# A change to a kernel

A Trainium2 kernel in raw Bass. Each change is traced through the code before it is run; then its result is given, and at the end why.

## The inputs

From the reference program:

~~~python
kernel_name = 'mk_perceiver_d4_seqx_r4_d57b8e'
~~~

The reference program's inputs, by name, type and shape:

~~~text
x: float32 [1, 128, 256]
ctx_1024: float32 [1, 12544, 256]
fside_SxS2_0: float32 [128, 12544]
fside_BxS2_0: float32 [1, 12544]
mask_BxS2_ik0: int32 [1, 12544]
mask_Bx1x1xS2_fk0: float32 [1, 1, 1, 12544]
L0_xattn_q_w: float32 [256, 256]
L0_xattn_q_b: float32 [256]
L0_xattn_k_w: float32 [256, 256]
L0_xattn_k_b: float32 [256]
L0_xattn_v_w: float32 [256, 256]
L0_xattn_v_b: float32 [256]
L0_attn_Wq: float32 [256, 256]
L0_attn_bq: float32 [256]
L0_attn_Wk: float32 [256, 256]
L0_attn_bk: float32 [256]
L0_attn_Wv: float32 [256, 256]
L0_attn_bv: float32 [256]
L0_ffn_Wg: float32 [256, 16]
L0_ffn_bg: float32 [16]
L0_ffn_w1: float32 [16, 256, 256]
L0_ffn_b1: float32 [16, 1]
L0_ffn_w2: float32 [16, 256, 256]
L0_ffn_b2: float32 [16, 1]
L0_ffn_w3: float32 [16, 256, 256]
L0_ffn_b3: float32 [16, 1]
L1_xattn_Wk: float32 [256, 256]
L1_xattn_bk: float32 [256]
L1_xattn_Wv: float32 [256, 256]
L1_xattn_bv: float32 [256]
L1_xattn_Wq: float32 [256, 256]
L1_xattn_bq: float32 [256]
L1_xattn_Wo: float32 [256, 256]
L1_xattn_bo: float32 [256]
L1_attn_Wq: float32 [256, 256]
L1_attn_Wk: float32 [256, 256]
L1_attn_Wv: float32 [256, 256]
L1_attn_Wb: float32 [256, 4]
L1_attn_conv_q_w: float32 [256, 4]
L1_attn_conv_k_w: float32 [256, 4]
L1_attn_conv_v_w: float32 [256, 4]
L1_attn_ms_w3: float32 [256, 3]
L1_attn_ms_w15: float32 [256, 15]
L1_attn_ms_w31: float32 [256, 31]
L1_attn_kernel_mix_w: float32 [192, 64]
L1_attn_channel_mixer_w: float32 [256, 256]
L1_attn_fusion_w1: float32 [268, 512]
L1_attn_fusion_b1: float32 [512]
L1_attn_fusion_w2: float32 [512, 12]
L1_attn_fusion_b2: float32 [12]
L1_attn_o_norm_w: float32 [64]
L1_attn_Wo: float32 [256, 256]
L1_ffn_gate_w: float32 [256, 8]
L1_ffn_w1: float32 [8, 256, 512]
L1_ffn_b1: float32 [8, 512]
L1_ffn_ln1_g: float32 [8, 512]
L1_ffn_ln1_b: float32 [8, 512]
L1_ffn_w2: float32 [8, 512, 256]
L1_ffn_b2: float32 [8, 256]
L1_ffn_ln_g: float32 [256]
L1_ffn_ln_b: float32 [256]
L2_xattn_wq: float32 [256, 256]
L2_xattn_bq: float32 [256]
L2_xattn_wk: float32 [256, 256]
L2_xattn_bk: float32 [256]
L2_xattn_wv: float32 [256, 256]
L2_xattn_bv: float32 [256]
L2_xattn_wo: float32 [256, 256]
L2_xattn_bo: float32 [256]
L2_attn_W: float32 [256, 768]
L2_ffn_w1: float32 [256, 1024]
L2_ffn_b1: float32 [1024]
L2_ffn_w2: float32 [1024, 256]
L2_ffn_b2: float32 [256]
L3_xattn_Wq: float32 [256, 256]
L3_xattn_bq: float32 [256]
L3_xattn_Wk: float32 [256, 256]
L3_xattn_bk: float32 [256]
L3_xattn_Wv: float32 [256, 256]
L3_xattn_bv: float32 [256]
L3_xattn_Wo: float32 [256, 256]
L3_xattn_bo: float32 [256]
L3_attn_ln_w: float32 [256]
L3_attn_ln_b: float32 [256]
L3_attn_w_qkv: float32 [768, 256]
L3_attn_w_out: float32 [256, 256]
L3_ffn_centroids: float32 [8, 256]
L3_ffn_ln_g: float32 [8, 256]
L3_ffn_ln_b: float32 [8, 256]
L3_ffn_w1: float32 [8, 1024, 256]
L3_ffn_b1: float32 [8, 1024]
L3_ffn_w2: float32 [8, 256, 1024]
L3_ffn_b2: float32 [8, 256]
~~~

## The kernel

This version passes the check below. Parts that the changes do not touch are left out, as marked.

~~~python
from contextlib import ExitStack
import numpy as np
import concourse.bass as bass
from concourse import mybir
F32 = mybir.dt.float32
I32 = mybir.dt.int32
F32R = mybir.dt.float32r
ALU = mybir.AluOpType
ACT = mybir.ActivationFunctionType
AX = mybir.AxisListType.X
P = 128
D = 256
DC = D // P
NKEYS = 12544
HX = 16
HD = D // HX
HPC = P // HD
BIG = 1e30
class Module:
    def __init__(self, nc, name):
        self.nc, self.name, self.stack, self.sems = nc, name, ExitStack(), {}
    def sb(self, name, shape, dtype=F32):
        return self.stack.enter_context(self.nc.sbuf_tensor(f"{self.name}_{name}", shape, dtype))
    def ps(self, name, shape=(P, 512), dtype=F32):
        return self.stack.enter_context(self.nc.psum_tensor(f"{self.name}_{name}", list(shape), dtype))
    def sem(self, name):
        if name not in self.sems:
            self.sems[name] = self.nc.alloc_semaphore(f"{self.name}_{name}")
        return self.sems[name]
    def end(self):
        self.nc.clear_and_free_semaphores(list(self.sems.values()))
        self.nc.all_engine_barrier()
        self.stack.close()
KB = 512
NBLK = NKEYS // KB
TAIL = NKEYS - NBLK * KB
S_RING = 4
T_RING = 2
P_RING = 8
PT_RING = 8
PROJECT_STEPS = (2, 4, 10, 14)
PROJ_COPY_STEPS = (3, 5, 12, 15)
OT_COPY_STEP = 6
ADD_STEP = 9
TURN_LAG = 3
COPY_LAG = 2
OUT_STEP = 8
DRAIN = 10
VW = 32
DVE_COPIES = (1,)
def cross_attention(nc, st, name, w, mask_kind):
    m = Module(nc, name)
    sb, ps, sem = m.sb, m.ps, m.sem
    x, ident = st["x"], st["ident"]
    has_wo = "wo" in w
    xn = sb("xn", [P, D])
    stats = sb("stats", [P, 6])
# ... lines 58 to 73 left out
    v = sb("v", [P, 2, KB // P, HX, VW])
    raw = sb("raw", [P, 2, KB], I32 if mask_kind == "int" else F32) if mask_kind else None
    pad = sb("pad", [P, 2, KB]) if mask_kind == "two" else None
    mask = sb("mask", [P, 2, KB]) if mask_kind else None
    block_max = sb("block_max", [P, HX])
    neg_max = sb("neg_max", [P, 2, HX])
    max_step = sb("max_step", [P, HX])
    alpha = sb("alpha", [P, HX])
# ... lines 82 to 91 left out
    HIGH, LOW = 0, 1
    PRODUCTS = ((HIGH, HIGH), (LOW, HIGH), (HIGH, LOW))
    SLOT = 2 * HD
    ROWS = len(PRODUCTS) * SLOT
    STACKED = len(PRODUCTS) * (P // SLOT) * 16
    LAST = NBLK
    keys = lambda b: TAIL if isinstance(b, int) and b == LAST else KB
    def loads(b, odd):
        return b // 2 + 1 if isinstance(b, int) else (b - odd) // 2 + 1
    def in_register(eng, value):
        return value if isinstance(value, int) else eng.to_reg(value)
    def lagging(b, odd, step, lag):
        h = step - lag
        if h >= 0:
            return (b, odd, h) if h < HX else None
        return None if isinstance(b, int) and b == 0 or h < -HX else (b - 1, 1 - odd, h + HX)
    def over_blocks(eng, body, peeled=0):
        body(0, 0)
        body(1, 1)
        with eng.Fori(1, (NBLK - peeled) // 2) as pair:
            body(pair * 2, 0)
            body(pair * 2 + 1, 1)
        for b in range(NBLK - peeled, LAST + 1):
            body(b, b % 2)
    def copied(h):
        return "probT_copied_dve" if h % 4 in DVE_COPIES else "probT_copied_act"
    def copies(b, h):
        mine = [i for i in range(HX) if copied(i) == copied(h)]
        return b * len(mine) + len([i for i in mine if i <= h]) if h >= 0 else \
            b * len(mine) - len([i for i in mine if i - HX > h])
    def copy_turned(e, copy, b, odd, h):
        nk = keys(b)
        e.wait_ge(sem("turned"), b * HX + h + 1)
        if not (isinstance(b, int) and b == 0 and h < PT_RING):
            e.wait_ge(sem("valued"), b * 4 + h // 4 - 1)
        copy(probT[:, h % PT_RING, 0:nk], p_t[h % T_RING][:, 0:nk]).then_inc(sem(copied(h)), 1)
    with nc.Block() as block:
        @block.sync
        def _(e):
# ... lines 131 to 140 left out
            def load(b, odd):
                nk = keys(b)
                late = not (isinstance(b, int) and b < 2)
                if late:
                    e.wait_ge(sem("ctx_split"), b - 1)
                e.dma_start(ctx[:, odd, :, 0:nk], ctx_dram[:, :, bass.ds(b * KB, nk)]).then_inc(sem(f"ctx_loaded_{odd}"), 16)
                if mask_kind:
                    if late:
                        e.wait_ge(sem("mask_made"), b - 1)
                    src = w["mask"]
                    if mask_kind == "two":
                        e.dma_start(raw[:, odd, 0:nk], src[:, bass.ds(b * KB, nk)]).then_inc(sem(f"mask_loaded_{odd}"), 16)
                        e.dma_start(pad[:, odd, 0:nk], w["pad"][:, bass.ds(b * KB, nk)].broadcast_to([P, nk])).then_inc(sem(f"mask_loaded_{odd}"), 16)
                    else:
                        e.dma_start(raw[:, odd, 0:nk], src[:, bass.ds(b * KB, nk)].broadcast_to([P, nk])).then_inc(sem(f"mask_loaded_{odd}"), 16)
            def stack(dst, src, signal):
                for slot, part in enumerate(src):
                    for pair in range(P // SLOT):
                        rows = slice(pair * SLOT, (pair + 1) * SLOT)
                        e.dma_start(dst(slice(slot * SLOT, (slot + 1) * SLOT), pair), part(rows, pair)).then_inc(signal, 16)
            def stack_k(b, odd):
                nk = keys(b)
                split, used = in_register(e, b * 4 + 2), in_register(e, (b - 1) * HX)
                e.wait_ge(sem("proj_copied"), split)
                if not (isinstance(b, int) and b < 2):
                    e.wait_ge(sem("scored"), used)
                stack(lambda slot, pair: k_stack[slot, odd, pair::P // SLOT, 0:nk].bitcast(F32),
                      [lambda rows, pair, kp=kp: kT[rows, odd, kp, :, 0:nk].bitcast(F32) for _, kp in PRODUCTS],
                      sem(f"k_stacked_{odd}"))
            def body(b, odd):
                if not (isinstance(b, int) and b + 2 > LAST):
                    load(b + 2, odd)
                if not (isinstance(b, int) and b == LAST):
                    stack_k(b + 1, 1 - odd)
            load(0, 0)
# ... lines 176 to 184 left out
        def _(e):
# ... lines 186 to 188 left out
            def split_ctx(b, odd):
                nk = keys(b)
                e.wait_ge(sem(f"ctx_loaded_{odd}"), loads(b, odd) * 16)
                if not (isinstance(b, int) and b < 2):
                    used = in_register(e, (b - 1) * 4)
                    e.wait_ge(sem("v_ones"), 1)
                    e.wait_ge(sem("projected"), used)
                high, low = ctx_part[:, odd, HIGH, :, 0:nk], ctx_part[:, odd, LOW, :, 0:nk]
                e.tensor_copy(high, ctx[:, odd, :, 0:nk]).then_inc(sem("ctx_high"), 1)
                e.wait_ge(sem("ctx_high"), b + 1)
                e.tensor_tensor(low, ctx[:, odd, :, 0:nk], high.bitcast(F32), ALU.subtract).then_inc(sem("ctx_split"), 1)
            def make_mask(b, odd):
                nk = keys(b)
                e.wait_ge(sem(f"mask_loaded_{odd}"), loads(b, odd) * (32 if mask_kind == "two" else 16))
                if not (isinstance(b, int) and b < 2):
                    used = in_register(e, (b - 1) * HX)
                    e.wait_ge(sem("v_ones"), 1)
                    e.wait_ge(sem("maxed"), used)
                r, q = raw[:, odd, 0:nk], mask[:, odd, 0:nk]
                if mask_kind == "int":
                    i = e.tensor_scalar(q, r, 0.0, -BIG, ALU.is_gt, ALU.mult)
                elif mask_kind == "float":
                    i = e.tensor_scalar(q, r, -1e9, None, ALU.mult)
                else:
                    i = e.tensor_tensor(q, r, pad[:, odd, 0:nk], ALU.add)
                i.then_inc(sem("mask_made"), 1)
            def body(b, odd):
                if not (isinstance(b, int) and b == LAST):
                    split_ctx(b + 1, 1 - odd)
                if mask_kind:
                    make_mask(b, odd)
            split_ctx(0, 0)
            over_blocks(e, body)
        @block.tensor
        def _(e):
            e.wait_ge(sem("normed"), 1)
            for c in range(DC):
                i = e.transpose(p_t[0][:, c * P:(c + 1) * P], xn[:, c * P:(c + 1) * P], ident[:])
            i.then_inc(sem("xn_turned"), 1)
            def project(b, odd, part):
                nk = keys(b)
                if part == 0:
                    e.wait_ge(sem("ctx_split"), b + 1)
                if not (isinstance(b, int) and b == 0 and part == 0):
                    e.wait_ge(sem("proj_copied"), b * 4 + part)
                if part == 2 and not (isinstance(b, int) and b < 2):
                    e.wait_ge(sem("added"), b - 1)
                steps = [(a, c, c == 0 and a == PRODUCTS[0], c == DC - 1 and a == PRODUCTS[-1])
                         for a in PRODUCTS for c in range(DC)]
                if part < 2:
                    for (wp, cp), c, start, stop in steps:
                        i = e.matmul(p_proj[:, 0:nk], wk_part[:, wp, c, part * P:(part + 1) * P],
                                     ctx_part[:, odd, cp, c, 0:nk], start=start, stop=stop)
                if part >= 2:
                    for t in range(2):
                        k0 = ((part - 2) * 2 + t) * P
                        if k0 < nk:
                            for (wp, cp), c, start, stop in steps:
                                i = e.matmul(p_proj[:, t * D:(t + 1) * D], ctx_part[:, odd, cp, c, k0:k0 + P],
                                             wv_part[:, wp, c, :], start=start, stop=stop)
                i.then_inc(sem("projected"), 1)
            def scores(b, odd, h):
                nk = keys(b)
                if not (isinstance(b, int) and b == 0 and h < S_RING):
                    e.wait_ge(sem("exped"), b * HX + h - S_RING + 1)
                e.matmul(p_s[h % S_RING][:, 0:nk], q_stack[0:ROWS, h, :], k_stack[0:ROWS, odd, h // 2, 0:nk],
                         start=True, stop=True).then_inc(sem("scored"), 1)
            def turn(b, odd, h):
                nk = keys(b)
                e.wait_ge(sem("exped"), b * HX + h + 1)
                if not (isinstance(b, int) and b == 0 and h < T_RING):
                    e.wait_ge(sem(copied(h - T_RING)), copies(b, h - T_RING))
                for t in range(nk // P):
                    i = e.transpose(p_t[h % T_RING][:, t * P:(t + 1) * P], prob[:, h % P_RING, t * P:(t + 1) * P], ident[:])
                i.then_inc(sem("turned"), 1)
            def values(b, odd, g):
                nk = keys(b)
                if g == 0:
                    e.wait_ge(sem("proj_copied"), (b + 1) * 4)
                if g == 0 and not (isinstance(b, int) and b == 0):
                    e.wait_ge(sem("oT_copied"), b)
                for s in range(4):
                    if s in (max(DVE_COPIES), 3):
                        e.wait_ge(sem(copied(4 * g + s)), copies(b, 4 * g + s))
                for t in range(nk // P):
                    for s in range(4):
                        h = 4 * g + s
                        i = e.matmul(p_oT[VW * s:VW * s + VW, g * P:(g + 1) * P], v[:, odd, t, h, :],
                                     probT[:, h % PT_RING, t * P:(t + 1) * P], start=t == 0, stop=t == nk // P - 1)
                i.then_inc(sem("valued"), 1)
            def turn_out(b, projected):
                e.wait_ge(sem("oT_copied"), b + 1)
                e.wait_ge(sem("proj_copied"), projected)
                if not (isinstance(b, int) and b == 0):
                    e.wait_ge(sem("added"), b)
                for g in range(4):
                    i = e.transpose(p_proj[:, g * P:(g + 1) * P], oT[:, g, :], ident[:])
                i.then_inc(sem("o_turned"), 1)
            def behind(b, odd, step):
                at = lagging(b, odd, step, TURN_LAG)
                if at:
                    turn(*at)
                if step % 4 == 1:
                    at = lagging(b, odd, step, 9)
                    if at:
                        values(at[0], at[1], at[2] // 4)
                if step % HX == OUT_STEP:
                    at = lagging(b, odd, step, HX + OUT_STEP)
                    if at:
                        turn_out(at[0], 4 * NBLK + 4 if step > HX or isinstance(b, int) and b == LAST else 4 * b + 6)
            def body(b, odd):
                last = isinstance(b, int) and b == LAST
                for h in range(HX):
                    if h == 0:
                        e.wait_ge(sem(f"k_stacked_{odd}"), loads(b, odd) * STACKED)
                    scores(b, odd, h)
                    behind(b, odd, h)
                    if h in PROJECT_STEPS and not last:
                        project(b + 1, 1 - odd, PROJECT_STEPS.index(h))
            e.wait_ge(sem("q_weights"), 32)
            e.wait_ge(sem("xnT_copied"), 1)
            for oc in range(DC):
                for c in range(DC):
                    i = e.matmul(p_t[1][:, oc * P:(oc + 1) * P], wq[:, c, oc * P:(oc + 1) * P], xnT[:, c, :],
                                 start=c == 0, stop=c == DC - 1)
            i.then_inc(sem("q_made"), 1)
            e.wait_ge(sem("kv_split"), 2)
            for part in range(4):
                project(0, 0, part)
            e.wait_ge(sem("q_stacked"), STACKED)
            over_blocks(e, body)
            for step in range(HX, HX + DRAIN):
                behind(LAST, LAST % 2, step)
            if has_wo:
                e.wait_ge(sem("o_final"), 1)
# ... lines 324 to 332 left out
        def _(e):
            e.wait_ge(sem("stats"), 2)
            e.activation(rstd[:, 0:1], rstd[:, 1:2], ACT.Sqrt).then_inc(sem("root"), 1)
            def copy_proj(b, odd, part):
                nk = keys(b)
                e.wait_ge(sem("projected"), b * 4 + part + 1)
                if part < 2:
                    e.activation(kT[:, odd, HIGH, part, 0:nk], p_proj[:, 0:nk], ACT.Identity,
                                 bias=bias_k[:, part:part + 1]).then_inc(sem("k_high"), 1)
                    return
                else:
                    t0 = (part - 2) * 2
                    nt = min(2, max(nk // P - t0, 0))
                    if nt:
                        i = e.activation(v[:, odd, t0:t0 + nt, :, 0:HD],
                                         p_proj[:, 0:nt * D].rearrange("p (t h d) -> p t h d", t=nt, h=HX), ACT.Copy)
                    else:
                        i = e.nop()
                i.then_inc(sem("proj_copied"), 1)
            def body(b, odd):
                first, last = isinstance(b, int) and b == 0, isinstance(b, int) and b == LAST
                nk = keys(b)
                for h in range(HX):
                    e.wait_ge(sem("maxed"), b * HX + h + 1)
                    if not (first and h < P_RING):
                        e.wait_ge(sem("turned"), b * HX + h - P_RING + 1)
                    e.activation(prob[:, h % P_RING, 0:nk], p_s[h % S_RING][:, 0:nk], ACT.Exp,
                                 bias=neg_max[:, odd, h:h + 1]).then_inc(sem("exped"), 1)
                    if h in PROJ_COPY_STEPS and not last:
                        copy_proj(b + 1, 1 - odd, PROJ_COPY_STEPS.index(h))
                    behind(b, odd, h)
            def behind(b, odd, step):
                if step % HX == 2:
                    at = lagging(b, odd, step, HX + 2)
                    if at:
                        rise(at[0])
                at = lagging(b, odd, step, COPY_LAG)
                if at and at[2] % 4 not in DVE_COPIES:
                    copy_turned(e, e.copy, *at)
            def rise(b):
                e.wait_ge(sem("stepped"), b + 1)
                if not (isinstance(b, int) and b == 0):
                    e.wait_ge(sem("scaled"), b)
                e.activation(alpha[:], max_step[:], ACT.Exp).then_inc(sem("alpha"), 1)
# ... lines 377 to 382 left out
            over_blocks(e, body)
            for step in range(HX, HX + DRAIN):
                behind(LAST, LAST % 2, step)
        @block.vector
        def _(e):
            e.bn_stats(stats[:], x[:]).then_inc(sem("bn"), 1)
            e.memset(acc[:], 0.0).then_inc(sem("acc_zero"), 1)
            e.memset(neg_max[:], BIG).then_inc(sem("acc_zero"), 1)
            e.wait_ge(sem("bn"), 1)
            e.bn_aggr(mean_var[:], stats[:]).then_inc(sem("stats"), 1)
# ... lines 393 to 399 left out
            e.tensor_copy(xnT[:].rearrange("p c n -> p (c n)"), p_t[0][:, 0:D]).then_inc(sem("xnT_copied"), 1)
            def k_low(b, odd, part):
                nk = keys(b)
                e.wait_ge(sem("k_high"), b * 2 + part + 1)
                e.scalar_tensor_tensor(kT[:, odd, LOW, part, 0:nk], p_proj[:, 0:nk], bias_k[:, part:part + 1],
                                       kT[:, odd, HIGH, part, 0:nk].bitcast(F32), ALU.add,
                                       ALU.subtract).then_inc(sem("proj_copied"), 1)
# ... lines 407 to 424 left out
            for part in range(2):
                k_low(0, 0, part)
            e.wait_ge(sem("acc_zero"), 2)
            def body(b, odd):
                first, last = isinstance(b, int) and b == 0, isinstance(b, int) and b == LAST
                nk = keys(b)
                if mask_kind:
                    e.wait_ge(sem("mask_made"), b + 1)
                for h in range(HX):
                    made = in_register(e, b * HX + h + 1)
                    if mask_kind:
                        e.wait_ge(sem("acc_zero"), 2)
                    e.wait_ge(sem("scored"), made)
                    s = p_s[h % S_RING][:, 0:nk]
                    if mask_kind:
                        e.tensor_tensor_reduce(s, s, mask[:, odd, 0:nk], 1.0, -3e38, ALU.add, ALU.max,
                                               block_max[:, h:h + 1]).then_inc(sem("head_maxed"), 1)
                    else:
                        e.tensor_reduce(block_max[:, h:h + 1], s, AX, ALU.max).then_inc(sem("head_maxed"), 1)
                    e.wait_ge(sem("head_maxed"), b * HX + h + 1)
                    e.scalar_tensor_tensor(neg_max[:, odd, h:h + 1], block_max[:, h:h + 1], -1.0,
                                           neg_max[:, 1 - odd, h:h + 1], ALU.mult, ALU.min).then_inc(sem("maxed"), 1)
                    if h in PROJ_COPY_STEPS[0:2] and not last:
                        k_low(b + 1, 1 - odd, PROJ_COPY_STEPS.index(h))
                    behind(b, odd, h)
                if not first:
                    e.wait_ge(sem("alpha"), b)
                e.wait_ge(sem("maxed"), (b + 1) * HX)
                e.tensor_tensor(max_step[:], neg_max[:, odd, :], neg_max[:, 1 - odd, :], ALU.subtract).then_inc(sem("stepped"), 1)
            def behind(b, odd, step):
                if step % HX == OT_COPY_STEP:
                    at = lagging(b, odd, step, HX + OT_COPY_STEP)
                    if at:
                        copy_oT(at[0])
                if step % HX == ADD_STEP:
                    at = lagging(b, odd, step, HX + ADD_STEP)
                    if at:
                        accumulate(at[0])
                at = lagging(b, odd, step, COPY_LAG)
                if at and at[2] % 4 in DVE_COPIES:
                    copy_turned(e, e.tensor_copy, *at)
            def copy_oT(b):
                e.wait_ge(sem("valued"), (b + 1) * 4)
                if not (isinstance(b, int) and b == 0):
                    e.wait_ge(sem("o_turned"), b)
                e.tensor_copy(oT[:].rearrange("p g n -> p (g n)"), p_oT[:]).then_inc(sem("oT_copied"), 1)
            def accumulate(b):
                e.wait_ge(sem("alpha"), b + 1)
                if not (isinstance(b, int) and b == 0):
                    e.wait_ge(sem("added"), b)
                a = acc[:, :, 0:HD + 1]
                e.tensor_tensor(a, a, alpha[:].unsqueeze(2).broadcast_to([P, HX, HD + 1]), ALU.mult).then_inc(sem("scaled"), 1)
                e.wait_ge(sem("scaled"), b + 1)
                e.wait_ge(sem("o_turned"), b + 1)
                e.tensor_tensor(a, a, p_proj[:].rearrange("p (h d) -> p h d", h=HX)[:, :, 0:HD + 1], ALU.add).then_inc(sem("added"), 1)
            over_blocks(e, body)
            for step in range(HX, HX + DRAIN):
                behind(LAST, LAST % 2, step)
            e.wait_ge(sem("added"), LAST + 1)
            e.reciprocal(rsum[:], acc[:, :, HD]).then_inc(sem("rsum"), 1)
# ... lines 485 to 501 left out
def chain(e, sem):
    count = [0]
    def link(i):
        count[0] += 1
        i.then_inc(sem, 1)
        e.wait_ge(sem, count[0])
    return link
def norm_scratch(m, tag):
    return m.sb(f"{tag}_stats", [P, 6]), m.sb(f"{tag}_mean_var", [P, 2]), m.sb(f"{tag}_rstd", [P, 2])
def norm_vector(e, m, link, tag, scratch, src, out, eps=1e-5):
    stats, mean_var, rstd = scratch
    link(e.bn_stats(stats[:], src))
    link(e.bn_aggr(mean_var[:], stats[:]))
    e.tensor_scalar(rstd[:, 1:2], mean_var[:, 1:2], eps, None, ALU.add).then_inc(m.sem(f"{tag}_var"), 1)
    e.wait_ge(m.sem(f"{tag}_root"), 1)
    link(e.reciprocal(rstd[:, 1:2], rstd[:, 0:1]))
    e.tensor_scalar(out, src, mean_var[:, 0:1], rstd[:, 1:2], ALU.subtract, ALU.mult).then_inc(m.sem(f"{tag}_normed"), 1)
def norm_scalar(e, m, tag, scratch):
    rstd = scratch[2]
    e.wait_ge(m.sem(f"{tag}_var"), 1)
    e.activation(rstd[:, 0:1], rstd[:, 1:2], ACT.Sqrt).then_inc(m.sem(f"{tag}_root"), 1)
def turn_chunks(e, ident, bank, src, chunks=DC):
    for c in range(chunks):
        i = e.transpose(bank[:, c * P:(c + 1) * P], src[:, c * P:(c + 1) * P], ident[:])
    return i
def project_turned(e, bank, w, xT, chunks_out=DC, at=0):
    for oc in range(chunks_out):
        for c in range(DC):
            i = e.matmul(bank[:, at + oc * P:at + (oc + 1) * P], w[:, c, oc * P:(oc + 1) * P], xT[:, c, :],
                         start=c == 0, stop=c == DC - 1)
    return i
def project_rows(e, out, xT, w, chunks=DC):
    for c in range(chunks):
        i = e.matmul(out, xT[:, c, :], w[:, c, :], start=c == 0, stop=c == chunks - 1)
    return i
def chunked(w):
    return w.rearrange("(c p) n -> p c n", p=P)
def one_head_attention(nc, st, name, w, kind):
    m = Module(nc, name)
    sb, ps, sem = m.sb, m.ps, m.sem
# ... lines 542 to 557 left out
    with nc.Block() as block:
        @block.sync
        def _(e):
            for t, src in loads:
                e.dma_start(t[:], src).then_inc(sem("weights"), 16)
# ... lines 563 to 588 left out
        def _(e):
# ... lines 590 to 596 left out
            i.then_inc(sem("k_copied"), 1)
            if not columns:
                e.wait_ge(sem("v_made"), 1)
                e.copy(v[:], p_v[:, 0:D]).then_inc(sem("v_copied"), 1)
# ... lines 601 to 603 left out
        def _(e):
# ... lines 605 to 621 left out
            else:
                link(e.tensor_tensor(s[:], p_s[:, 0:P], mask[:], ALU.mult))
                link(e.tensor_scalar(zero[:], s[:], 0.0, -9e15, ALU.is_equal, ALU.mult))
                link(e.tensor_tensor(s[:], s[:], zero[:], ALU.add))
            link(e.tensor_reduce(top[:], s[:], AX, ALU.max))
            e.tensor_scalar(low[:], top[:], -1.0, None, ALU.mult).then_inc(sem("low"), 1)
            e.wait_ge(sem("exped"), 1)
# ... lines 629 to 639 left out
def token_choice_experts(nc, st, name, w):
    m = Module(nc, name)
    sb, ps, sem = m.sb, m.ps, m.sem
    x, ident = st["x"], st["ident"]
    E, K, RING = 16, 64, 4
# ... lines 645 to 656 left out
    with nc.Block() as block:
        @block.sync
        def _(e):
            for t, src in ((wg, chunked(w["wg"])), (bg, w["bg"]), (b12, w["b12"]), (b3, w["b3"])):
                e.dma_start(t[:], src).then_inc(sem("gate_weights"), 16)
            for x_ in range(E):
                if x_ >= RING:
                    e.wait_ge(sem("y_made"), x_ - RING + 1)
                for t, src in ((w1, w["w1"]), (w2, w["w2"]), (w3, w["w3"])):
                    e.dma_start(t[:, x_ % RING, :, :], chunked(src[x_])).then_inc(sem(f"expert_loaded_{x_ % RING}"), 16)
# ... lines 667 to 721 left out
        def _(e):
# ... lines 723 to 728 left out
            link(e.tensor_scalar(logits[:], p_g[0:E, 0:P], bg[:, 0:1], None, ALU.add))
            link(e.tensor_reduce(top[:], logits[:], AX, ALU.max))
            e.tensor_scalar(low[:], top[:], -1.0, None, ALU.mult).then_inc(sem("low"), 1)
            e.wait_ge(sem("exped"), 1)
            link(e.reciprocal(inv[:], total[:]))
            link(e.tensor_scalar(prob[:], prob[:], inv[:, 0:1], None, ALU.mult))
            for k in range(K // 8):
                src = prob if k == 0 else left
                link(e.max(best[:], src[:]))
                link(e.match_replace(left[:], best[:], src[:], -1.0))
            link(e.tensor_scalar(left[:], left[:], 0.0, None, ALU.is_lt))
# ... lines 740 to 750 left out
def top_two_experts(nc, st, name, w):
    m = Module(nc, name)
    sb, ps, sem = m.sb, m.ps, m.sem
    x, ident = st["x"], st["ident"]
    E, H = 8, 512
    HC = H // P
# ... lines 757 to 776 left out
    with nc.Block() as block:
        @block.sync
        def _(e):
            small = ((gate, chunked(w["gate"])), (b1, w["b1"]), (g1, w["g1"]), (b1n, w["b1n"]), (b2, w["b2"]),
                     (out_g, w["out_g"]), (out_b, w["out_b"]))
            for t, src in small:
                e.dma_start(t[:], src).then_inc(sem("small_weights"), 16)
            for x_ in range(E):
                e.dma_start(w1[:, x_], chunked(w["w1"][x_])).then_inc(sem(f"w1_loaded_{x_}"), 16)
            for x_ in range(E):
                e.dma_start(w2[:, x_], chunked(w["w2"][x_])).then_inc(sem(f"w2_loaded_{x_}"), 16)
        @block.gpsimd
        def _(e):
            e.memset(ones[:], 1.0).then_inc(sem("constants"), 1)
            for k in range(E):
                e.memset(gates[:, E + k:E + k + 1], -1.0 - k).then_inc(sem("constants"), 1)
            for k in range(8):
                e.memset(wanted[:, k:k + 1], -1.0 - k).then_inc(sem("constants"), 1)
# ... lines 795 to 814 left out
            def second(x_):
                e.wait_ge(sem("activated"), x_ + 1)
                e.wait_ge(sem(f"w2_loaded_{x_}"), 16)
                if x_ >= 2:
                    e.wait_ge(sem("y_added"), x_ - 1)
                project_rows(e, p_y[x_ % 2][:, 0:D], a[:, x_ % 2], w2[:, x_], HC).then_inc(sem("y_made"), 1)
# ... lines 821 to 849 left out
        def _(e):
# ... lines 851 to 855 left out
            link(e.tensor_copy(logits[:], p_g[:, 0:E]))
            link(e.tensor_reduce(low[:], logits[:], AX, ALU.max))
            e.tensor_scalar(low[:], low[:], -1.0, None, ALU.mult).then_inc(sem("low"), 1)
            e.wait_ge(sem("exped"), 1)
# ... lines 860 to 900 left out
TAPS = (3, 15, 31)
LEAD = max(TAPS) - 1
def delta_rule_attention(nc, st, name, w):
    m = Module(nc, name)
    sb, ps, sem = m.sb, m.ps, m.sem
    x, ident = st["x"], st["ident"]
    NH, HW = 4, 64
    LEVELS = 7
    H2 = 2 * D
    HC = H2 // P
    G = 3 * NH
# ... lines 912 to 935 left out
    AT, BT = sb("AT", [P, NH, P]), sb("BT", [P, NH, P])
    X, XT, Y = sb("X", [P, NH, P]), sb("XT", [P, NH, P]), sb("Y", [P, NH, P])
# ... lines 938 to 946 left out
    o, part, oss, oinv = sb("o", [P, NH, HW]), sb("part", [P, NH, HW]), sb("oss", [P, NH]), sb("oinv", [P, 2, NH])
# ... lines 948 to 956 left out
    ALL = 16 * len(loads)
    def half(h):
        return slice(HW * (h % 2), HW * (h % 2) + HW), h // 2
    with nc.Block() as block:
        @block.sync
        def _(e):
            for t, src in loads:
                e.dma_start(t, src).then_inc(sem("weights"), 16)
        @block.gpsimd
        def _(e):
            e.memset(pre[:, :, :, 0:3], 0.0).then_inc(sem("pads"), 1)
            e.memset(vpad[:, :, 0:LEAD], 0.0).then_inc(sem("pads"), 1)
# ... lines 969 to 1068 left out
        def _(e):
# ... lines 1070 to 1074 left out
            for i in range(3):
# ... lines 1076 to 1087 left out
                e.wait_ge(sem("convolved_part"), 2 * (i + 1))
                e.nop().then_inc(sem("convolved"), 1)
            for i in range(3):
                e.wait_ge(sem("sigmoids"), i + 1)
# ... lines 1092 to 1102 left out
            link(e.tensor_copy(branch[:, 2].rearrange("p a b -> p (a b)"), bank[5][:, 0:D]))
            e.nop().then_inc(sem("branch_copied"), 1)
            e.wait_ge(sem("roots"), 1)
            link(e.reciprocal(scl[:], root[:]))
            n8 = nat[:, 0:2].rearrange("p i h d -> p (i h) d")
            link(e.tensor_tensor(n8, n8, scl[:].unsqueeze(2).broadcast_to([P, 2 * NH, HW]), ALU.mult))
            e.nop().then_inc(sem("rows_ready"), 1)
            e.wait_ge(sem("beta_done"), 1)
            over = beta[:].unsqueeze(2).broadcast_to([P, NH, HW])
            e.tensor_tensor(kb[:], nat[:, 1], over, ALU.mult).then_inc(sem("rows_ready"), 1)
            link(e.tensor_tensor(vb[:], branch[:, 2], over, ALU.mult))
            e.nop().then_inc(sem("rows_ready"), 1)
            for n, (dst, out) in enumerate(((AT, 2), (locT, 6))):
                e.wait_ge(sem("products"), n + 1)
# ... lines 1117 to 1126 left out
            for level in range(LEVELS):
                link(e.tensor_tensor(BT[:], AT[:], below[:, level, :].unsqueeze(1).broadcast_to([P, NH, P]), ALU.mult))
                e.nop().then_inc(sem("B_masked"), 1)
                e.wait_ge(sem("BX_made"), level + 1)
                e.tensor_copy(flat(Y), bank[4][:]).then_inc(sem("BX_copied"), 1)
# ... lines 1132 to 1134 left out
                link(e.tensor_tensor(flat(XT), flat(XT), bank[0][:], ALU.subtract))
                e.nop().then_inc(sem("X_updated"), 1)
            e.wait_ge(sem("u_made"), 1)
            e.tensor_copy(flat(u), bank[4][:, 0:D]).then_inc(sem("u_copied"), 1)
            for s, (n, t) in enumerate(zip(TAPS, taps)):
                for j in range(n):
# ... lines 1141 to 1146 left out
                    e.wait_ge(sem("ms_taps"), 2 * (sum(TAPS[:s]) + j + 1))
            e.nop().then_inc(sem("ms_made"), 1)
            e.wait_ge(sem("delta_made"), 1)
            link(e.tensor_copy(branch[:, 1].rearrange("p a b -> p (a b)"), bank[5][:, 0:D]))
# ... lines 1151 to 1153 left out
            link(e.tensor_scalar(absmean[:], absmean[:], 1.0 / HW, None, ALU.mult))
            e.nop().then_inc(sem("means_made"), 1)
            e.wait_ge(sem("means_turned"), 1)
            e.tensor_copy(absT[:], bank[6][0:G, 0:P]).then_inc(sem("absT_copied"), 1)
# ... lines 1158 to 1184 left out
STEP = 256.0
MAGIC = 1.5 * 2.0 ** 23
def rounded_ffn(nc, st, name, w):
    m = Module(nc, name)
    sb, ps, sem = m.sb, m.ps, m.sem
    x, ident = st["x"], st["ident"]
    F = 1024
    FC = F // P
# ... lines 1193 to 1203 left out
    with nc.Block() as block:
        @block.sync
        def _(e):
            for t, src in ((w1, chunked(w["w1"])), (w2, chunked(w["w2"])), (b1, w["b1"]), (b2, w["b2"])):
                e.dma_start(t[:], src).then_inc(sem("weights"), 16)
        @block.gpsimd
        def _(e):
            e.memset(ones[:], 1.0).then_inc(sem("ones"), 1)
# ... lines 1212 to 1229 left out
        def _(e):
            norm_scalar(e, m, "ln", scratch)
            for k in range(2):
                e.wait_ge(sem("piece_ends"), k + 1)
                e.activation(y[:, k, :], left[:, k, :], ACT.Gelu).then_inc(sem("gelus"), 1)
        @block.vector
        def _(e):
# ... lines 1237 to 1240 left out
            def rounded(dst, src):
                link(e.tensor_scalar(dst, src, STEP, MAGIC, ALU.mult, ALU.add))
                link(e.tensor_scalar(dst, dst, MAGIC, 1.0 / STEP, ALU.subtract, ALU.mult))
# ... lines 1244 to 1260 left out
            rounded(hT[:].rearrange("p c n -> p (c n)"), c[:])
            e.nop().then_inc(sem("h_done"), 1)
            e.wait_ge(sem("out_made"), 1)
            rounded(out[:], p_o[:, 0:D])
            e.tensor_tensor(x[:], x[:], out[:], ALU.add)
    m.end()
def window_attention(nc, st, name, w):
    m = Module(nc, name)
    sb, ps, sem = m.sb, m.ps, m.sem
    x, ident = st["x"], st["ident"]
    NH, HW = 4, 64
# ... lines 1272 to 1289 left out
    with nc.Block() as block:
        @block.sync
        def _(e):
            for t, src in loads:
                e.dma_start(t[:], src).then_inc(sem("weights"), 16)
        @block.tensor
        def _(e):
# ... lines 1297 to 1315 left out
            for h in range(NH):
                i = e.matmul(p_o[:, h * HW:(h + 1) * HW], probT[:, h, :], v[:, h * HW:(h + 1) * HW], start=True, stop=True)
            i.then_inc(sem("valued"), 1)
            e.wait_ge(sem("o_done"), 1)
            turn_chunks(e, ident, p_t, o[:].rearrange("p h d -> p (h d)")).then_inc(sem("o_turned"), 1)
# ... lines 1321 to 1323 left out
        def _(e):
            norm_scalar(e, m, "ln", scratch)
            norm_scalar(e, m, "ln2", scratch2)
            e.wait_ge(sem("v_made"), 1)
            e.copy(v[:], p_v[:, 0:D]).then_inc(sem("v_copied"), 1)
            e.wait_ge(sem("low"), 1)
            for h in range(NH):
                e.activation(prob[:, h, :], s[:, h, :], ACT.Exp, bias=low[:, h:h + 1],
                             accum_out=total[:, h:h + 1]).then_inc(sem("exped"), 1)
        @block.vector
        def _(e):
# ... lines 1335 to 1347 left out
            H = HW // 2
# ... lines 1349 to 1363 left out
            link(e.reciprocal(inv[:], total[:]))
            e.wait_ge(sem("valued"), 1)
            e.tensor_tensor(o[:], p_o[:, 0:D].rearrange("p (h d) -> p h d", h=NH),
                            inv[:].unsqueeze(2).broadcast_to([P, NH, HW]), ALU.mult).then_inc(sem("o_done"), 1)
# ... lines 1368 to 1373 left out
def nearest_expert(nc, st, name, w):
    m = Module(nc, name)
    sb, ps, sem = m.sb, m.ps, m.sem
    x, ident = st["x"], st["ident"]
    E, F, RING = 8, 1024, 4
    FC = F // P
# ... lines 1380 to 1396 left out
        def _(e):
            for t, src in small:
                e.dma_start(t[:], src).then_inc(sem("small_weights"), 16)
            for x_ in range(E):
                if x_ >= RING:
                    e.wait_ge(sem("y_made"), x_ - RING + 1)
                e.dma_start(w1[:, x_ % RING], chunked(w["w1"][x_])).then_inc(sem(f"expert_loaded_{x_ % RING}"), 16)
                e.dma_start(w2[:, x_ % RING], chunked(w["w2"][x_])).then_inc(sem(f"expert_loaded_{x_ % RING}"), 16)
# ... lines 1405 to 1413 left out
            def first(x_):
                e.wait_ge(sem(f"expert_loaded_{x_ % RING}"), 32 * (x_ // RING + 1))
                e.wait_ge(sem("xe_made"), x_ + 1)
                if x_ >= 2:
                    e.wait_ge(sem("h_low"), x_ - 1)
                    e.wait_ge(sem("h_high"), x_ - 1)
                project_turned(e, p_h[x_ % 2], w1[:, x_ % RING], xe[:, x_ % 2], FC).then_inc(sem("h_made"), 1)
            def second(x_):
                e.wait_ge(sem("h_low"), x_ + 1)
                e.wait_ge(sem("h_high"), x_ + 1)
                if x_ >= 2:
                    e.wait_ge(sem("y_added"), x_ - 1)
                project_rows(e, p_y[x_ % 2][:, 0:D], h[:, x_ % 2], w2[:, x_ % RING], FC).then_inc(sem("y_made"), 1)
# ... lines 1427 to 1437 left out
        def _(e):
            for k in range(E):
                e.memset(aff[:, E + k:E + k + 1], -3.0e38 - k * 1e36).then_inc(sem("fillers"), 1)
            for k in range(8):
                e.memset(wanted[:, k:k + 1], -3.0e38 - k * 1e36).then_inc(sem("fillers"), 1)
# ... lines 1443 to 1466 left out
            def affine(x_):
                if x_ >= 2:
                    e.wait_ge(sem("h_made"), x_ - 1)
                for c in range(DC):
                    i = e.tensor_scalar(xe[:, x_ % 2, c, :], xhT[:, c, :], g[:, x_, c:c + 1], b[:, x_, c:c + 1],
                                        ALU.mult, ALU.add)
                i.then_inc(sem("xe_made"), 1)
            def add_y(x_):
                e.wait_ge(sem("y_made"), x_ + 1)
                if x_:
                    e.wait_ge(sem("y_added"), x_)
                e.scalar_tensor_tensor(x[:], p_y[x_ % 2][:, 0:D], weight[:, x_:x_ + 1], x[:],
                                       ALU.mult, ALU.add).then_inc(sem("y_added"), 1)
# ... lines 1480 to 1516 left out
        def _(e):
            e.dma_start(st["x"][:], a["x"]).then_inc(m.sem("loaded"), 16)
            e.dma_start(st["ident"][:], a["c_ident"]).then_inc(m.sem("loaded"), 16)
            e.dma_start(st["head_rows"][:], a["c_head_rows"]).then_inc(m.sem("loaded"), 16)
            e.wait_ge(m.sem("loaded"), 48)
    def L0_xattn():
        cross_attention(nc, st, "L0x", {"ctxT": a["ctxT"], "mask": a["mask_BxS2_ik0"], "wq": a["L0_xattn_q_w"],
                        "bq": a["L0_xattn_q_b"], "wk": a["L0_xattn_k_w"], "bk": a["L0_xattn_k_b"],
                        "wv": a["L0_xattn_v_w"], "bv": a["L0_xattn_v_b"]}, "int")
    def L1_xattn():
        cross_attention(nc, st, "L1x", {"ctxT": a["ctxT"], "mask": a["fside_SxS2_0"], "pad": a["fside_BxS2_0"],
                        "wq": a["L1_xattn_Wq"], "bq": a["L1_xattn_bq"], "wk": a["L1_xattn_Wk"],
                        "bk": a["L1_xattn_bk"], "wv": a["L1_xattn_Wv"], "bv": a["L1_xattn_bv"],
                        "wo": a["L1_xattn_Wo"], "bo": a["L1_xattn_bo"]}, "two")
    def L2_xattn():
        cross_attention(nc, st, "L2x", {"ctxT": a["ctxT"], "wq": a["L2_xattn_wq"], "bq": a["L2_xattn_bq"],
                        "wk": a["L2_xattn_wk"], "bk": a["L2_xattn_bk"], "wv": a["L2_xattn_wv"],
                        "bv": a["L2_xattn_bv"], "wo": a["L2_xattn_wo"], "bo": a["L2_xattn_bo"]}, None)
    def L3_xattn():
        cross_attention(nc, st, "L3x", {"ctxT": a["ctxT"], "mask": a["mask_Bx1x1xS2_fk0"], "wq": a["L3_xattn_Wq"],
                        "bq": a["L3_xattn_bq"], "wk": a["L3_xattn_Wk"], "bk": a["L3_xattn_bk"],
                        "wv": a["L3_xattn_Wv"], "bv": a["L3_xattn_bv"], "wo": a["L3_xattn_Wo"],
                        "bo": a["L3_xattn_bo"]}, "float")
    def L0_attn():
        one_head_attention(nc, st, "L0a", {"wq": a["L0_attn_Wq"], "bq": a["L0_attn_bq"], "wk": a["L0_attn_Wk"],
                           "bk": a["L0_attn_bk"], "wv": a["L0_attn_Wv"], "bv": a["L0_attn_bv"],
                           "mask": a["c_after"]}, "columns")
    def L2_attn():
        qkv = [a["L2_attn_W"][:, i * D:(i + 1) * D] for i in range(3)]
        one_head_attention(nc, st, "L2a", {"wq": qkv[0], "wk": qkv[1], "wv": qkv[2], "mask": a["c_upper"]}, "upper")
    def L0_ffn():
        token_choice_experts(nc, st, "L0f", {"wg": a["L0_ffn_Wg"], "bg": a["L0_ffn_bg"], "b12": a["L0_ffn_b12"],
                             "b3": a["L0_ffn_b3"], "w1": a["L0_ffn_w1"], "w2": a["L0_ffn_w2"], "w3": a["L0_ffn_w3"]})
    def L1_attn():
        w = {n: a[f"L1_attn_{n}"] for n in ("Wq", "Wk", "Wv", "Wb", "Wo", "short", "ms3", "ms15", "ms31", "mix")}
        w.update(mixer=a["L1_attn_channel_mixer_w"], fw1=a["L1_attn_fusion_w1"], fb1=a["L1_attn_fusion_b1"],
                 fw2=a["L1_attn_fusion_w2"], fb2=a["L1_attn_fusion_b2"], onorm=a["L1_attn_o_norm_w"],
                 below=a["c_below"], causalT=a["c_upper"])
        delta_rule_attention(nc, st, "L1a", w)
    def L1_ffn():
        top_two_experts(nc, st, "L1f", {"gate": a["L1_ffn_gate_w"], "w1": a["L1_ffn_w1"], "b1": a["L1_ffn_b1"],
                        "g1": a["L1_ffn_ln1_g"], "b1n": a["L1_ffn_ln1_b"], "w2": a["L1_ffn_w2"],
                        "b2": a["L1_ffn_b2"], "out_g": a["L1_ffn_ln_g"], "out_b": a["L1_ffn_ln_b"]})
    def L2_ffn():
        rounded_ffn(nc, st, "L2f", {n: a[f"L2_ffn_{n}"] for n in ("w1", "b1", "w2", "b2")})
    def L3_attn():
        window_attention(nc, st, "L3a", {"ln_w": a["L3_attn_ln_w"], "ln_b": a["L3_attn_ln_b"],
                         "wqkv": a["L3_attn_w_qkv"], "wo": a["L3_attn_w_out"], "cos": a["c_cos"],
                         "sin": a["c_sin"], "mask": a["c_window"]})
    def L3_ffn():
        nearest_expert(nc, st, "L3f", {"cent": a["L3_ffn_centroids"], "g": a["L3_ffn_ln_g"], "b": a["L3_ffn_ln_b"],
                       "w1": a["L3_ffn_w1"], "b1": a["L3_ffn_b1"], "w2": a["L3_ffn_w2"], "b2": a["L3_ffn_b2"]})
# ... lines 1569 to 1576 left out
        def _(e):
            e.dma_start(a["out"], st["x"][:]).then_inc(m.sem("stored"), 16)
            e.wait_ge(m.sem("stored"), 16)
    m.end()
def lay_out(inputs):
# ... lines 1582 to 1584 left out
    T = lambda v: np.ascontiguousarray(np.swapaxes(v, -1, -2))
# ... lines 1586 to 1642 left out
def kernel(**inputs):
    import concourse.bacc as bacc
    from concourse.bass_utils import run_bass_kernel_spmd
    nc = bacc.Bacc("TRN2", target_bir_lowering=False, num_devices=1)
    arrays = lay_out(inputs)
    a = {n: nc.dram_tensor(f"in_{n}", list(v.shape), mybir.dt.from_np(v.dtype), kind="ExternalInput").ap()
         for n, v in arrays.items()}
    a["out"] = nc.dram_tensor("out_x", [P, D], F32, kind="ExternalOutput").ap()
    build(nc, a)
    r = run_bass_kernel_spmd(nc, [{f"in_{n}": v for n, v in arrays.items()}], core_ids=[0])
    return r.results[0]["out_x"].reshape(1, P, D)
~~~

## The check

Each version is built for the chip and then run in the instruction-level simulator with its race detector on. The run must end, and the outputs must be finite and agree with the reference within bounds. A version can fail by a data race, a semaphore race, a deadlock, NaN or inf, wrong values, a read of memory that it has not written, or a refusal by the build. The simulator fills memory that was never written with NaN and refuses most reads of bytes that still belong to an earlier tile.

## Change 1, to the kernel above

~~~diff
--- before.py
+++ after.py
@@ -38,8 +38,8 @@
 T_RING = 2
 P_RING = 8
 PT_RING = 8
-PROJECT_STEPS = (2, 4, 10, 14)
-PROJ_COPY_STEPS = (3, 5, 12, 15)
+PROJECT_STEPS = {0: ((0, 1),), 3: ((1, 1),), 10: ((2, 0),), 11: ((2, 1),), 13: ((3, 0),), 14: ((3, 1),)}
+PROJ_COPY_STEPS = (1, 4, 12, 15)
 OT_COPY_STEP = 6
 ADD_STEP = 9
 TURN_LAG = 3
@@ -201,7 +201,7 @@
                 nk = keys(b)
                 e.wait_ge(sem(f"mask_loaded_{odd}"), loads(b, odd) * (32 if mask_kind == "two" else 16))
                 if not (isinstance(b, int) and b < 2):
-                    used = in_register(e, (b - 1) * HX)
+                    used = in_register(e, (b - 1) * (HX // 2))
                     e.wait_ge(sem("v_ones"), 1)
                     e.wait_ge(sem("maxed"), used)
                 r, q = raw[:, odd, 0:nk], mask[:, odd, 0:nk]
@@ -225,13 +225,14 @@
             for c in range(DC):
                 i = e.transpose(p_t[0][:, c * P:(c + 1) * P], xn[:, c * P:(c + 1) * P], ident[:])
             i.then_inc(sem("xn_turned"), 1)
-            def project(b, odd, part):
+            def project(b, odd, part, half=None):
                 nk = keys(b)
+                halves = (0, 1) if half is None or part < 2 else (half,)
                 if part == 0:
                     e.wait_ge(sem("ctx_split"), b + 1)
-                if not (isinstance(b, int) and b == 0 and part == 0):
+                if 0 in halves and not (isinstance(b, int) and b == 0 and part == 0):
                     e.wait_ge(sem("proj_copied"), b * 4 + part)
-                if part == 2 and not (isinstance(b, int) and b < 2):
+                if part == 2 and 0 in halves and not (isinstance(b, int) and b < 2):
                     e.wait_ge(sem("added"), b - 1)
                 steps = [(a, c, c == 0 and a == PRODUCTS[0], c == DC - 1 and a == PRODUCTS[-1])
                          for a in PRODUCTS for c in range(DC)]
@@ -240,13 +241,18 @@
                         i = e.matmul(p_proj[:, 0:nk], wk_part[:, wp, c, part * P:(part + 1) * P],
                                      ctx_part[:, odd, cp, c, 0:nk], start=start, stop=stop)
                 if part >= 2:
-                    for t in range(2):
+                    i = None
+                    for t in halves:
                         k0 = ((part - 2) * 2 + t) * P
                         if k0 < nk:
                             for (wp, cp), c, start, stop in steps:
                                 i = e.matmul(p_proj[:, t * D:(t + 1) * D], ctx_part[:, odd, cp, c, k0:k0 + P],
                                              wv_part[:, wp, c, :], start=start, stop=stop)
-                i.then_inc(sem("projected"), 1)
+                if 1 in halves:
+                    if i is None:
+                        e.nop().then_inc(sem("projected"), 1)
+                    else:
+                        i.then_inc(sem("projected"), 1)
             def scores(b, odd, h):
                 nk = keys(b)
                 if not (isinstance(b, int) and b == 0 and h < S_RING):
@@ -261,21 +267,25 @@
                 for t in range(nk // P):
                     i = e.transpose(p_t[h % T_RING][:, t * P:(t + 1) * P], prob[:, h % P_RING, t * P:(t + 1) * P], ident[:])
                 i.then_inc(sem("turned"), 1)
-            def values(b, odd, g):
+            def values(b, odd, g, half):
                 nk = keys(b)
-                if g == 0:
+                nt = nk // P // 2
+                if half == 1:
+                    pass
+                elif g == 0:
                     e.wait_ge(sem("proj_copied"), (b + 1) * 4)
-                if g == 0 and not (isinstance(b, int) and b == 0):
+                if half == 0 and g == 0 and not (isinstance(b, int) and b == 0):
                     e.wait_ge(sem("oT_copied"), b)
                 for s in range(4):
-                    if s in (max(DVE_COPIES), 3):
+                    if half == 0 and s in (max(DVE_COPIES), 3):
                         e.wait_ge(sem(copied(4 * g + s)), copies(b, 4 * g + s))
-                for t in range(nk // P):
+                for t in range(half * nt, half * nt + nt):
                     for s in range(4):
                         h = 4 * g + s
                         i = e.matmul(p_oT[VW * s:VW * s + VW, g * P:(g + 1) * P], v[:, odd, t, h, :],
                                      probT[:, h % PT_RING, t * P:(t + 1) * P], start=t == 0, stop=t == nk // P - 1)
-                i.then_inc(sem("valued"), 1)
+                if half == 1:
+                    i.then_inc(sem("valued"), 1)
             def turn_out(b, projected):
                 e.wait_ge(sem("oT_copied"), b + 1)
                 e.wait_ge(sem("proj_copied"), projected)
@@ -288,10 +298,10 @@
                 at = lagging(b, odd, step, TURN_LAG)
                 if at:
                     turn(*at)
-                if step % 4 == 1:
-                    at = lagging(b, odd, step, 9)
+                if step % 4 in (1, 2):
+                    at = lagging(b, odd, step, 8 + step % 4)
                     if at:
-                        values(at[0], at[1], at[2] // 4)
+                        values(at[0], at[1], at[2] // 4, step % 4 - 1)
                 if step % HX == OUT_STEP:
                     at = lagging(b, odd, step, HX + OUT_STEP)
                     if at:
@@ -303,8 +313,8 @@
                         e.wait_ge(sem(f"k_stacked_{odd}"), loads(b, odd) * STACKED)
                     scores(b, odd, h)
                     behind(b, odd, h)
-                    if h in PROJECT_STEPS and not last:
-                        project(b + 1, 1 - odd, PROJECT_STEPS.index(h))
+                    for part, half in PROJECT_STEPS.get(h, ()) if not last else ():
+                        project(b + 1, 1 - odd, part, half)
             e.wait_ge(sem("q_weights"), 32)
             e.wait_ge(sem("xnT_copied"), 1)
             for oc in range(DC):
@@ -353,7 +363,7 @@
                 first, last = isinstance(b, int) and b == 0, isinstance(b, int) and b == LAST
                 nk = keys(b)
                 for h in range(HX):
-                    e.wait_ge(sem("maxed"), b * HX + h + 1)
+                    e.wait_ge(sem("maxed"), b * (HX // 2) + h // 2 + 1)
                     if not (first and h < P_RING):
                         e.wait_ge(sem("turned"), b * HX + h - P_RING + 1)
                     e.activation(prob[:, h % P_RING, 0:nk], p_s[h % S_RING][:, 0:nk], ACT.Exp,
@@ -441,15 +451,17 @@
                                                block_max[:, h:h + 1]).then_inc(sem("head_maxed"), 1)
                     else:
                         e.tensor_reduce(block_max[:, h:h + 1], s, AX, ALU.max).then_inc(sem("head_maxed"), 1)
-                    e.wait_ge(sem("head_maxed"), b * HX + h + 1)
-                    e.scalar_tensor_tensor(neg_max[:, odd, h:h + 1], block_max[:, h:h + 1], -1.0,
-                                           neg_max[:, 1 - odd, h:h + 1], ALU.mult, ALU.min).then_inc(sem("maxed"), 1)
+                    if h % 2:
+                        two = slice(h - 1, h + 1)
+                        e.wait_ge(sem("head_maxed"), b * HX + h + 1)
+                        e.scalar_tensor_tensor(neg_max[:, odd, two], block_max[:, two], -1.0,
+                                               neg_max[:, 1 - odd, two], ALU.mult, ALU.min).then_inc(sem("maxed"), 1)
                     if h in PROJ_COPY_STEPS[0:2] and not last:
                         k_low(b + 1, 1 - odd, PROJ_COPY_STEPS.index(h))
                     behind(b, odd, h)
                 if not first:
                     e.wait_ge(sem("alpha"), b)
-                e.wait_ge(sem("maxed"), (b + 1) * HX)
+                e.wait_ge(sem("maxed"), (b + 1) * (HX // 2))
                 e.tensor_tensor(max_step[:], neg_max[:, odd, :], neg_max[:, 1 - odd, :], ALU.subtract).then_inc(sem("stepped"), 1)
             def behind(b, odd, step):
                 if step % HX == OT_COPY_STEP:
~~~

### Trace

1. The diff, in order.
- Constants: `PROJECT_STEPS` becomes a dict from step to (part, half). `PROJ_COPY_STEPS` goes from (3, 5, 12, 15) to (1, 4, 12, 15). Touches `p_proj`, `kT`, `v`, `projected`, `k_high`, `proj_copied`.
- `make_mask`: the `maxed` threshold goes from (b-1)*16 to (b-1)*8.
- `project`: gains `half`; the waits depend on `0 in halves`, the increment on `1 in halves`, with a nop if no matmul was made.
- `values`: split in two halves of t; waits in half 0, `valued` in half 1.
- Tensor `behind`: calls `values` at step%4 of 1 and 2.
- Tensor `body`: dispatches by `PROJECT_STEPS.get(h, ())`.
- Scalar `body`: waits `maxed` at b*8 + h//2 + 1.
- Vector `body`: `neg_max` is updated for two heads at once at odd h, one `maxed` per pair; the closing wait is (b+1)*8.

2. `maxed` counts. One increment per odd h gives 8 per block. Scalar's threshold for block 0 is 1 for h=0,1, 2 for h=2,3, 3 for h=4,5, 8 for h=14,15. Vector's closing wait for block 0 is 8, for block 24 it is 200 = 25*8. `make_mask` for block 2 waits 8, meaning all of block 0 is finished with `mask[:, 0]`. Every printed user of `maxed` carries the new factor, so the totals agree.

3. Operands of the paired update. `two` at h=1 is slice(0, 2); `block_max[:, two]`, `neg_max[:, odd, two]` and `neg_max[:, 1 - odd, two]` are each [128, 2], in fp32, in SBUF, starting at partition 0. Are both columns of `block_max` landed? The wait `head_maxed` >= b*16 + h + 1 is 2 at h=1, which covers the writes of h=0 and h=1. The Trainium skill says the vector engine's drain alone does not make such a read safe, and here the semaphore does it. `neg_max[:, 1]` at block 0 holds BIG from the memset, ordered by `e.wait_ge(sem("acc_zero"), 2)`. Closed.

4. The score banks. Scalar's Exp at h=0 reads `p_s[0]` after `maxed` 1, which comes after `head_maxed` 2, so the in-place mask add on bank 0 is done. Tensor's `scores` for h=4 waits `exped` >= 1 before it writes `p_s[0]` again. With pairing, Exp of h=0 needs score 1 to be made; the ring has four slots, so scores 0 to 3 go out with no wait on `exped` in block 0. No cycle through the score ring itself.

5. Tensor's projections within block 0, for b+1 = 1. At h=0: (0, 1), and part < 2 makes halves (0, 1): waits `ctx_split` 2 and `proj_copied` 4, then increments `projected` to 5. At h=3: part 1 waits `proj_copied` 5, then `projected` becomes 6. Parts 2 and 3 have half 0 at h=10 and 13 with the waits, half 1 at h=11 and 14 with the increment. Half 0 fills columns 0 to 255 of `p_proj` and half 1 columns 256 to 511. Each half is a complete accumulation group, so by the Trainium skill's account of zero regions the second group's clear of the bank's bits costs the finished first group nothing. The queue position between the halves holds `scores`, `turn` and `values`, which go to other buffers. Closed.

6. Does `turn_out` at step 8 collide with the moved projections? It waits `proj_copied` at 4*b + 6 with the lagged block number b, that is both K parts of the next block copied; part 2 starts at h=10 with `added` >= b-1 for `project`'s own b. The order of uses on `p_proj` stays K0, K1, turn_out, V0, V1. Closed.

7. `values` split. Full block: nt = 2, t = 0,1 then 2,3. Tail of 256: nt = 1, t = 0 then 1, and stop at t == 1. In step 9 of block 0, `lagging(0, 0, 9, 9)` gives h=0, g=0; in step 10, lag 10 gives h=0 again, half 1. Do two open groups meet in one bank? Group g has columns g*128 to g*128+127 of `p_oT` and finishes before the next g starts, at step 13. The four s slices sit in separate quadrants. Drain steps run to 25: step 25 and lag 9 gives h=16, outside, so None; step 21 gives h=12, g=3, and step 22 its second half. Closed.

8. The move of `PROJ_COPY_STEPS` against the pairing. Question: can the vector engine's `k_low` at its new steps still get `k_high` when scalar now waits on pairs? The slice `PROJ_COPY_STEPS[0:2]` is (1, 4).

Vector at block 0, h=1: the pair update issues first and makes `maxed` 1. Then `k_low(1, 1, 0)` waits `k_high` >= 1*2 + 0 + 1 = 3. Scalar at h=0 and h=1 needs `maxed` >= 1, issues both Exps, then `copy_proj(1, 1, 0)` waits `projected` >= 5, which tensor gave at h=0, and raises `k_high` to 3 (2 from block 0). This step proceeds.

9. Second step, h=4. Vector at h=2 reduces, at h=3 makes `maxed` 2. At h=4, `if h % 2:` is false, so nothing raises `maxed`. Next comes `if h in PROJ_COPY_STEPS[0:2] and not last:` with 4 in (1, 4), so `k_low(1, 1, 1)` executes `e.wait_ge(sem("k_high"), b * 2 + part + 1)`, a wait for 4.

Who raises `k_high` to 4? Only `copy_proj(1, 1, 1)` on scalar, placed in its body after the Exp of h=4. That body begins h=4 with `e.wait_ge(sem("maxed"), b * (HX // 2) + h // 2 + 1)` = 0 + 2 + 1 = 3.

Who raises `maxed` to 3? Only the vector pair update at h=5, which is after `k_low(1, 1, 1)` in the same stream. Vector therefore waits for scalar's `k_high` 4, and scalar waits for vector's `maxed` 3.

10. Could another producer break that cycle? The printed increments of `maxed` are the pair update alone, and of `k_high` the `copy_proj` branch alone. Lines 377 to 382 of scalar stand between the definitions and `over_blocks`; they must carry the copies for block 0, since `k_low(0, 0, part)` on vector waits for `k_high` 1 and 2. Even one surplus increment there would break the passing counts, so the level on entry is 2. In the earlier form, `maxed` was raised for h=5 before `k_low` at h=5, so the same placement was free of the cycle. At step 1, an odd step, the pair is raised first; 4 is even, and there it is not.

11. What the other engines do. Tensor at h=3 gets `exped` 1 for `turn(0, 0, 0)` and `proj_copied` 5 from the first `k_low`, so `projected` 6 is made. Exps of h=0 to 3 complete with `maxed` 2, so scores up to h=7 can go. Tensor's `turn` of h=4 at step 7 waits `exped` 5, which never comes. Gpsimd and sync soon stop too. Nothing before this point shows an unordered access: the reads of `block_max`, `neg_max`, `p_s` and `p_proj` up to h=4 are each under a wait.

12. Weighing. The stop is in block 0 of the first module, L0x, at its fifth head, and does not depend on timing: two in-order streams each wait for an increment placed later in the other. Counts, operands and the split groups hold. The version is expected to hang, with vector on `k_high` 4 and scalar on `maxed` 3.

Verdict before the run: it deadlocks (chance of passing: 2 in 100).

### Result

The version deadlocked.

~~~text
DeadlockException: Deadlock detected!
simulate(): machine quiescent with 14 timeline(s) still parked — deadlock:
  Core 0: DVE waits for ACT, ACT waits for DVE.
  The program has branches, so an instruction said to be still to come may never run.
  Core 0: DVE is stuck at I-2452 (TensorScalarPtr, kernel.py:414): L0x_k_high (Sem137) is 3 and must be >= 4. ACT I-1753 (Activation, kernel.py:350) would add 1, but comes 1 instruction after I-1751, where ACT is stuck; 6 more instructions would add to i
~~~

## Trying a fix

Step 9 found it: DVE's `L0x_k_high` is 3, needs 4; ACT I-1753 would add it but ACT is stuck at I-1751, likely the `maxed` wait; the message is cut. `k_low` needs an odd head: step 5 keeps pairing. Steps 12 and 15 call no `k_low`.

~~~diff
--- before.py
+++ after.py
@@ -40,5 +40,5 @@
 PT_RING = 8
 PROJECT_STEPS = {0: ((0, 1),), 3: ((1, 1),), 10: ((2, 0),), 11: ((2, 1),), 13: ((3, 0),), 14: ((3, 1),)}
-PROJ_COPY_STEPS = (1, 4, 12, 15)
+PROJ_COPY_STEPS = (1, 5, 12, 15)
 OT_COPY_STEP = 6
 ADD_STEP = 9
~~~

At head 5 the vector engine raises `maxed` to 3 before `k_low`, so scalar passes the Exps of heads 4 and 5 and raises `k_high` to 4. `projected` 6 is made at tensor step 3, and `turn_out` needs the copy only at step 8. The new risk is a fault hidden behind the first stop, in the split `values` or step 12, where scalar waits for head 13's maximum. Tensor issues that score before its projection wait, so a pass is likely. Chance of passing: 88 in 100.

The patched version passed the check.

The pass confirms that moving the shared step to an odd head removes the cycle in every block, and that no other fault was hidden behind it in the simulator; the patched version was not run on a chip. The patch cures the fault and adds no wait. It gives up the change's step 4: the second K copy and its `k_low` run at head 5, as before. By the code, step 3 would also serve, untested.

## Why change 1 failed

The rule comes from the code: an engine's wait must not precede, in its stream, an increment that the awaited engine needs before it can raise the awaited semaphore. The earlier kernel raised `maxed` for every head before a `k_low` of the same step, so any step was safe from this cycle. The Trainium skill calls the ScalarE and VectorE queues strict FIFO, so a chip would hang too (not run).

The trace in hindsight. The verdict was right, by the real cause. Steps 8 and 9 decided it, and both hold.

Step 6 is false where it says `turn_out` "waits `proj_copied` at 4*b + 6 with the lagged block number b". The call passes `at[0]`, which is b-1, as the block, but 4*b + 6 uses the current b: it equals 4*(b+1)+2, both K parts of block b+1. The order of `p_proj` uses given there still stands.

Step 10 rested on the left-out scalar lines for the entry level 2 of `k_high`; the message's 3 after one more copy agrees with it. Scalar's wait on `maxed` is not named by the message. It follows from the code: between the two copies in block 0, where `rise` is not called, `maxed` is the only semaphore raised by vector on which the printed scalar lines wait.

To carry over. When a semaphore is changed from one increment per step to one per pair, check each wait placed on a step that no longer increments: list what the awaited engine needs first, and whether that comes later in the waiting engine's own stream.
